# Complete hand-synchronised kernel for the gated cross-attention and MoE block: split-fp16 projections, lagged attention pipeline, on-chip routing, dense expert phase

A Trainium2 kernel in raw Bass, reviewed for correctness before it was run.

## The reference

~~~python
import numpy as np
import jax
import jax.numpy as jnp
def _softmax(x, axis=-1):
    return jax.nn.softmax(x, axis=axis)
def _gelu(x):
    return jax.nn.gelu(x, approximate=True)
def _silu(x):
    return jax.nn.silu(x)
def _sigmoid(x):
    return jax.nn.sigmoid(x)
def _layernorm(x, axis=-1, eps=1e-05):
    m = jnp.mean(x, axis=axis, keepdims=True)
    v = jnp.var(x, axis=axis, keepdims=True)
    return (x - m) / jnp.sqrt(v + eps)
def _scatter_add(tgt, idx, src, axis=0):
    return tgt.at[idx].add(src)
def _segment_sum(src, seg, n):
    return jax.ops.segment_sum(src, seg, n)
kernel_name = 'mk_flamingo_gated_d1_seqx_r8_ee8ec2'
def setup_inputs(seed: int=0):
    np.random.seed(seed)
    _w = jnp.asarray
    def _rec_inputs():
        import jax
        import jax.numpy as jnp
        _rk = jax.random.key(seed)
        x = -0.0002928 + 1 * jax.random.normal(jax.random.fold_in(_rk, 1), (32, 128, 128), jnp.float32)
        _lenS = 128 - jax.random.randint(jax.random.fold_in(_rk, 7), (32,), 0, max(1, 128 // 4) + 1, jnp.int32)
        _lenS2 = 128 - jax.random.randint(jax.random.fold_in(_rk, 8), (32,), 0, max(1, 128 // 4) + 1, jnp.int32)
        _ctx_1024P = jax.random.normal(jax.random.fold_in(_rk, 11), (32, 16, 128), jnp.float32)
        _ctx_1024c = jax.random.dirichlet(jax.random.fold_in(_rk, 511), 0.3 * jnp.ones((16,), jnp.float32), (32, 128))
        _ctx_1024t = jnp.einsum('bsk,bkd->bsd', _ctx_1024c, _ctx_1024P)
        _ctx_1024t = _ctx_1024t * jax.lax.rsqrt(jnp.mean(jnp.square(_ctx_1024t)) + 1e-12) * 0.953939
        ctx_1024 = 1.43633e-05 + 1.0001 * (_ctx_1024t + 0.3 * jax.random.normal(jax.random.fold_in(_rk, 611), (32, 128, 128), jnp.float32))
        _g = jax.random.normal(jax.random.fold_in(_rk, 9001), (2, 1), jnp.float32)
        _g = jnp.sign(_g) * jnp.maximum(jnp.abs(_g), 1.0) + (_g == 0) * 1.0
        g_xattn = _g[0]
        g_ffn = _g[1]
        return (x, ctx_1024, g_xattn, g_ffn)
    x, ctx_1024, g_xattn, g_ffn = _rec_inputs()
    def _L0_xattn_setup():
        import jax, jax.numpy as jnp
        import numpy as np
        D, H = (128, 16)
        DH = D // H
        def _split_heads(z):
            b, t, _ = z.shape
            return z.reshape(b, t, H, DH).transpose(0, 2, 1, 3)
        key = jax.random.key(seed)
        ks = jax.random.split(key, 11)
        b, t, ta = (2, 256, 1500)
        s = 1.0 / np.sqrt(D)
        return {'x': jax.random.normal(ks[0], (b, t, D), dtype=jnp.float32), 'xa': jax.random.normal(ks[1], (b, ta, D), dtype=jnp.float32), 'Wqkv': jax.random.normal(ks[2], (D, 3 * D), dtype=jnp.float32) * s, 'bqkv': jax.random.normal(ks[3], (3 * D,), dtype=jnp.float32) * 0.01, 'Wqkv_aux': jax.random.normal(ks[4], (D, 3 * D), dtype=jnp.float32) * s, 'bqkv_aux': jax.random.normal(ks[5], (3 * D,), dtype=jnp.float32) * 0.01, 'Wo': jax.random.normal(ks[6], (D, D), dtype=jnp.float32) * s, 'bo': jax.random.normal(ks[7], (D,), dtype=jnp.float32) * 0.01, 'g': jnp.zeros((H,), dtype=jnp.float32)}
    _L0_xattn_all = _L0_xattn_setup()
    _L0_xattn_in = {k: v for k, v in _L0_xattn_all.items() if k in ('Wqkv', 'bqkv', 'Wqkv_aux', 'bqkv_aux', 'Wo', 'bo', 'g')}
    del _L0_xattn_all
    def _L0_ffn_setup():
        import jax, jax.numpy as jnp
        import numpy as np
        B, S, H = (2, 256, 128)
        E, F, K = (64, 64, 8)
        G, TG = (8, 4)
        SCALE = 2.5
        F_SH = 64
        def _gate(x, gate_w, gate_bias):
            scores = jax.nn.sigmoid(x @ gate_w.T)
            sc = scores + gate_bias[None, :]
            T = x.shape[0]
            group_scores = jax.lax.top_k(sc.reshape(T, G, E // G), 2)[0].sum(-1)
            _, gidx = jax.lax.top_k(group_scores, TG)
            gmask = jnp.zeros((T, G), sc.dtype).at[jnp.arange(T)[:, None], gidx].set(1.0)
            smask = jnp.repeat(gmask, E // G, axis=1)
            masked = jnp.where(smask > 0, sc, -jnp.inf)
            _, tidx = jax.lax.top_k(masked, K)
            tw = jnp.take_along_axis(scores, tidx, axis=1)
            tw = tw / (tw.sum(-1, keepdims=True) + 1e-20)
            return (tidx, tw * SCALE)
        key = jax.random.key(seed)
        ks = jax.random.split(key, 9)
        def w(k, shape, fan_in):
            return jax.random.normal(k, shape, jnp.float32) / np.float32(np.sqrt(fan_in))
        return {'hidden_states': jax.random.normal(ks[0], (B, S, H), jnp.float32), 'gate_w': w(ks[1], (E, H), H), 'gate_bias': jax.random.normal(ks[2], (E,), jnp.float32) * 0.01, 'We_gate': w(ks[3], (E, H, F), H), 'We_up': w(ks[4], (E, H, F), H), 'We_down': w(ks[5], (E, F, H), F), 'Ws_gate': w(ks[6], (H, F_SH), H), 'Ws_up': w(ks[7], (H, F_SH), H), 'Ws_down': w(ks[8], (F_SH, H), F_SH)}
    _L0_ffn_all = _L0_ffn_setup()
    _L0_ffn_in = {k: v for k, v in _L0_ffn_all.items() if k in ('gate_w', 'gate_bias', 'We_gate', 'We_up', 'We_down', 'Ws_gate', 'Ws_up', 'Ws_down')}
    del _L0_ffn_all
    return {'x': x, 'ctx_1024': ctx_1024, 'g_xattn': g_xattn, 'g_ffn': g_ffn, 'L0_xattn_Wqkv': _L0_xattn_in['Wqkv'], 'L0_xattn_bqkv': _L0_xattn_in['bqkv'], 'L0_xattn_Wqkv_aux': _L0_xattn_in['Wqkv_aux'], 'L0_xattn_bqkv_aux': _L0_xattn_in['bqkv_aux'], 'L0_xattn_Wo': _L0_xattn_in['Wo'], 'L0_xattn_bo': _L0_xattn_in['bo'], 'L0_xattn_g': _L0_xattn_in['g'], 'L0_ffn_gate_w': _L0_ffn_in['gate_w'], 'L0_ffn_gate_bias': _L0_ffn_in['gate_bias'], 'L0_ffn_We_gate': _L0_ffn_in['We_gate'], 'L0_ffn_We_up': _L0_ffn_in['We_up'], 'L0_ffn_We_down': _L0_ffn_in['We_down'], 'L0_ffn_Ws_gate': _L0_ffn_in['Ws_gate'], 'L0_ffn_Ws_up': _L0_ffn_in['Ws_up'], 'L0_ffn_Ws_down': _L0_ffn_in['Ws_down']}
def reference(x, ctx_1024, g_xattn, g_ffn, L0_xattn_Wqkv, L0_xattn_bqkv, L0_xattn_Wqkv_aux, L0_xattn_bqkv_aux, L0_xattn_Wo, L0_xattn_bo, L0_xattn_g, L0_ffn_gate_w, L0_ffn_gate_bias, L0_ffn_We_gate, L0_ffn_We_up, L0_ffn_We_down, L0_ffn_Ws_gate, L0_ffn_Ws_up, L0_ffn_Ws_down):
    import jax
    import jax.numpy as jnp
    def _L0_xattn_ref(x, xa, Wqkv, bqkv, Wqkv_aux, bqkv_aux, Wo, bo, g):
        import jax, jax.numpy as jnp
        import numpy as np
        D, H = (128, 16)
        DH = D // H
        def _split_heads(z):
            b, t, _ = z.shape
            return z.reshape(b, t, H, DH).transpose(0, 2, 1, 3)
        qkv = x @ Wqkv + bqkv
        qkv_a = xa @ Wqkv_aux + bqkv_aux
        q, k, v = (_split_heads(c) for c in jnp.split(qkv, 3, axis=-1))
        qa, ka, va = (_split_heads(c) for c in jnp.split(qkv_a, 3, axis=-1))
        scale = 1.0 / jnp.sqrt(jnp.float32(DH))
        dots = jnp.einsum('bhqd,bhkd->bhqk', q, k) * scale
        dots_aux = jnp.einsum('bhqd,bhkd->bhqk', q, ka) * scale
        p = jax.nn.softmax(dots, axis=-1)
        pa = jax.nn.softmax(dots_aux, axis=-1)
        h_main = jnp.einsum('bhqk,bhkd->bhqd', p, v)
        h_aux = jnp.einsum('bhqk,bhkd->bhqd', pa, va)
        gate = jax.nn.sigmoid(g).reshape(1, H, 1, 1)
        out = h_main * (1.0 - gate) + h_aux * gate
        b, _, t, _ = out.shape
        out = out.transpose(0, 2, 1, 3).reshape(b, t, H * DH)
        return out @ Wo + bo
    def _L0_ffn_ref(hidden_states, gate_w, gate_bias, We_gate, We_up, We_down, Ws_gate, Ws_up, Ws_down):
        import jax, jax.numpy as jnp
        import numpy as np
        B, S, H = (2, 256, 128)
        E, F, K = (64, 64, 8)
        G, TG = (8, 4)
        SCALE = 2.5
        F_SH = 64
        def _gate(x, gate_w, gate_bias):
            scores = jax.nn.sigmoid(x @ gate_w.T)
            sc = scores + gate_bias[None, :]
            T = x.shape[0]
            group_scores = jax.lax.top_k(sc.reshape(T, G, E // G), 2)[0].sum(-1)
            _, gidx = jax.lax.top_k(group_scores, TG)
            gmask = jnp.zeros((T, G), sc.dtype).at[jnp.arange(T)[:, None], gidx].set(1.0)
            smask = jnp.repeat(gmask, E // G, axis=1)
            masked = jnp.where(smask > 0, sc, -jnp.inf)
            _, tidx = jax.lax.top_k(masked, K)
            tw = jnp.take_along_axis(scores, tidx, axis=1)
            tw = tw / (tw.sum(-1, keepdims=True) + 1e-20)
            return (tidx, tw * SCALE)
        b, s, h = hidden_states.shape
        x = hidden_states.reshape(-1, h).astype(jnp.float32)
        tidx, tw = _gate(x, gate_w, gate_bias)
        T = x.shape[0]
        w_dense = jnp.zeros((T, E), tw.dtype).at[jnp.arange(T)[:, None], tidx].add(tw)
        def body(acc, ws):
            wg, wu, wdn, cw = ws
            hmid = jax.nn.silu(x @ wg) * (x @ wu)
            return (acc + cw[:, None] * (hmid @ wdn), None)
        y, _ = jax.lax.scan(body, jnp.zeros_like(x), (We_gate, We_up, We_down, w_dense.T))
        y = y.reshape(b, s, h)
        shared = jax.nn.silu(hidden_states @ Ws_gate) * (hidden_states @ Ws_up) @ Ws_down
        return y + shared
    x = x + jnp.tanh(g_xattn[0]) * _L0_xattn_ref(_layernorm(x, axis=-1), ctx_1024, L0_xattn_Wqkv, L0_xattn_bqkv, L0_xattn_Wqkv_aux, L0_xattn_bqkv_aux, L0_xattn_Wo, L0_xattn_bo, L0_xattn_g)
    x = x + jnp.tanh(g_ffn[0]) * _L0_ffn_ref(_layernorm(x, axis=-1), L0_ffn_gate_w, L0_ffn_gate_bias, L0_ffn_We_gate, L0_ffn_We_up, L0_ffn_We_down, L0_ffn_Ws_gate, L0_ffn_Ws_up, L0_ffn_Ws_down)
    return x
_drawn_inputs = setup_inputs
def setup_inputs(seed=0):
    import zlib
    import numpy as np
    out = dict(_drawn_inputs(seed))
    spreads = {'L0_xattn_g': (0.0, 0.1)}
    factors = {}
    for name, (base, spread) in spreads.items():
        noise = np.random.default_rng([zlib.crc32(name.encode()), seed]).standard_normal(out[name].shape)
        drawn = base * np.exp(spread * noise) if base else spread * noise
        out[name] = jnp.asarray(drawn.astype(out[name].dtype))
    for name, factor in factors.items():
        out[name] = (out[name] * factor).astype(out[name].dtype)
    return out
~~~

## The kernel

A first version; none has passed the check yet.

The kernel runs the whole block on one core: layernorm, self and auxiliary attention with a per-head gate, output projection, second layernorm, grouped top-k routing, all 64 experts and the shared expert. Most projections use fp16 high and low halves, so three fast products stand in for an fp32 one. The softmax maximum enters the transposed score product as two extra contraction rows. Work is emitted slot by slot into per-engine queues, each instruction waits on tokens of earlier ones, and the eight PSUM banks and the large query buffers are reused by the expert phase.

~~~python
from contextlib import ExitStack
import numpy as np
import concourse.bass as bass
from concourse import mybir
P = 128
NB = 32
NS = 8
NTOK = NB * P
SCALE = float(1.0 / np.sqrt(8.0))
MDIV = 16.0
EPS = 1e-5
BIG = 1.0e30
LAG = 2
ALU = mybir.AluOpType
ACT = mybir.ActivationFunctionType
F32 = mybir.dt.float32
F16 = mybir.dt.float16
AX_X = mybir.AxisListType.X
class Sem:
    def __init__(self, handle):
        self.h = handle
        self.n = 0
class Queue:
    def __init__(self):
        self.q = []
        self.reached = {}
    def wait(self, toks):
        for t in toks:
            if t is None:
                continue
            s, v = t
            if self.reached.get(id(s), 0) < v:
                self.reached[id(s)] = v
                self._w(s.h, v)
    def _w(self, h, v):
        self.q.append(lambda e: e.wait_ge(h, v))
    def put(self, fn, after=(), sig=None, by=1):
        self.wait(after)
        if sig is None:
            self.q.append(fn)
            return None
        sig.n += by
        h = sig.h
        self.q.append(lambda e: fn(e).then_inc(h, by))
        return (sig, sig.n)
    def play(self, e):
        for fn in self.q:
            fn(e)
class Ops:
    def __init__(self):
        self.pe, self.act, self.dve, self.pool, self.sp = Queue(), Queue(), Queue(), Queue(), Queue()
    def mm(self, out, lhsT, rhs, start=True, stop=True, after=(), sig=None):
        return self.pe.put(lambda e: e.matmul(out, lhsT, rhs, start=start, stop=stop), after, sig)
    def tr(self, out, in_, ident, after=(), sig=None):
        return self.pe.put(lambda e: e.transpose(out, in_, ident), after, sig)
    def actf(self, out, in_, func, bias=0.0, scale=1.0, after=(), sig=None):
        return self.act.put(lambda e: e.activation(out, in_, func, bias=bias, scale=scale), after, sig)
    def acopy(self, out, in_, after=(), sig=None):
        return self.act.put(lambda e: e.copy(out, in_), after, sig)
    def copy(self, q, out, in_, after=(), sig=None):
        return q.put(lambda e: e.tensor_copy(out, in_), after, sig)
    def tt(self, q, out, a, b, op, after=(), sig=None):
        return q.put(lambda e: e.tensor_tensor(out, a, b, op), after, sig)
    def ts(self, q, out, a, s1, s2, op0, op1, after=(), sig=None):
        if s2 is None:
            return q.put(lambda e: e.tensor_scalar(out, a, s1, None, op0), after, sig)
        return q.put(lambda e: e.tensor_scalar(out, a, s1, s2, op0, op1), after, sig)
    def stt(self, out, a, s, b, op0, op1, after=(), sig=None):
        return self.dve.put(lambda e: e.scalar_tensor_tensor(out, a, s, b, op0, op1), after, sig)
    def red(self, out, in_, op, after=(), sig=None):
        return self.dve.put(lambda e: e.tensor_reduce(out, in_, AX_X, op), after, sig)
    def recip(self, out, in_, after=(), sig=None):
        return self.dve.put(lambda e: e.reciprocal(out, in_), after, sig)
    def memset(self, q, out, v, after=(), sig=None):
        return q.put(lambda e: e.memset(out, v), after, sig)
    def dma(self, q, out, in_, after=(), sig=None):
        return q.put(lambda e: e.dma_start(out, in_), after, sig, by=16)
def bc(ap, shape):
    return ap.to_broadcast(shape)
def program(nc, x, ctxT, wA, wO, wG, wSd, cols, row, wEg, wEu, wEd, consts, out):
    o = Ops()
    PE, AC, DV, PL, SP = o.pe, o.act, o.dve, o.pool, o.sp
    with ExitStack() as st:
        def sb(name, shape, dt=F32):
            return st.enter_context(nc.sbuf_tensor(name, shape, dt))
        def sem(name):
            return Sem(st.enter_context(nc.semaphore(name)))
        pe_w = sem("pe_w")
        pe_s = sem("pe_s")
        pe_st = sem("pe_st")
        pe_pv = sem("pe_pv")
        ac_w = sem("ac_w")
        ac_e = sem("ac_e")
        dv_w = sem("dv_w")
        dv_m = sem("dv_m")
        pl_w = sem("pl_w")
        wstage = sb("wstage", [P, 640 + P + 192 + P])
        WG = sb("WG", [P, 2, 4096], F16)
        wst = [sb(f"wst{i}", [P, 512]) for i in range(2)]
        cst = sb("cst", [P, P])
        wAh = sb("wAh", [P, 640], F16)
        wAl = sb("wAl", [P, 640], F16)
        wOh = sb("wOh", [P, P], F16)
        wOl = sb("wOl", [P, P], F16)
        wGh = sb("wGh", [P, 192], F16)
        wGl = sb("wGl", [P, 192], F16)
        wSh = sb("wSh", [64, P], F16)
        wSl = sb("wSl", [64, P], F16)
        colT = sb("colT", [P, 8])
        rowT = sb("rowT", [1, 210])
        bcT = sb("bcT", [P, 210])
        gcol = sb("gcol", [P, 4])
        cB = sb("cB", [P, P])
        TBO = sb("TBO", [P, P])
        TT = sb("TT", [P, 2])
        G2 = sb("G2", [P, 16, 2])
        ones = sb("ones", [1, P])
        small = sb("small", [P, 32])
        ident = cst[:, 0:P]
        XS = [sb(f"XS{i}", [P, 4, P]) for i in range(4)]
        CX = [sb(f"CX{i}", [P, 512]) for i in range(2)]
        CT = [sb(f"CT{i}", [P, 2, 512], F16) for i in range(3)]
        XN = sb("XN", [P, 4, P])
        XT = [sb(f"XT{i}", [P, 2, 512], F16) for i in range(3)]
        F = [sb(f"F{i}", [P, 512]) for i in range(2)]
        HL = [sb(f"HL{i}", [P, 2, 512], F16) for i in range(3)]
        QB = [sb(f"QB{i}", [P, 4, 4, 512], F16) for i in range(2)]
        KP = [[sb(f"KP{i}_{a}", [P, 4, 512], F16) for a in range(2)] for i in range(2)]
        mrow = sb("mrow", [1, 512], F16)
        M = [sb(f"M{i}", [P, 32]) for i in range(2)]
        mT = [sb(f"mT{i}", [32, P], F16) for i in range(2)]
        V = [sb(f"V{i}", [P, 16, 2, 32]) for i in range(2)]
        E = [sb(f"E{i}", [P, 512]) for i in range(5)]
        OP = [sb(f"OP{i}", [P, 512]) for i in range(2)]
        R = [sb(f"R{i}", [P, 16, 2]) for i in range(2)]
        RG = [sb(f"RG{i}", [P, 16, 2]) for i in range(2)]
        NR = [sb(f"NR{i}", [P, 16, 2, 8]) for i in range(2)]
        O = [sb(f"O{i}", [P, 4, P]) for i in range(2)]
        OF = sb("OF", [P, 512])
        OT = sb("OT", [P, 2, 512], F16)
        XB = sb("XB", [P, 4, P])
        X1 = sb("X1", [P, NB, P])
        st1 = sb("st1", [P, 4, 6])
        mv1 = sb("mv1", [P, 4, 2])
        rs1 = sb("rs1", [P, 4])
        st2 = sb("st2", [P, 4, 6])
        mv2 = sb("mv2", [P, 4, 2])
        rs2 = sb("rs2", [P, 4])
        mh = sb("mh", [P, 4])
        X2 = sb("X2", [P, 4, P])
        XF = sb("XF", [P, 512])
        X2T = sb("X2T", [P, NS, 2, 512], F16)
        EX = sb("EX", [P, 4, 64])
        EX1 = sb("EX1", [P, 4, 64])
        SG = sb("SG", [P, 4, 64])
        SC = sb("SC", [P, 4, 64])
        H4 = sb("H4", [P, 4, 8, 4])
        L4 = sb("L4", [P, 4, 8, 4])
        H2 = sb("H2", [P, 4, 8, 2])
        T2a = sb("T2a", [P, 4, 8, 2])
        T2b = sb("T2b", [P, 4, 8, 2])
        L2 = sb("L2", [P, 4, 8, 2])
        H1 = sb("H1", [P, 4, 8])
        T1a = sb("T1a", [P, 4, 8])
        T1b = sb("T1b", [P, 4, 8])
        L1 = sb("L1", [P, 4, 8])
        GS = sb("GS", [P, 4, 12])
        GR = sb("GR", [P, 4, 12])
        G8 = sb("G8", [P, 4, 8])
        PN = sb("PN", [P, 4, 8])
        MS = sb("MS", [P, 4, 64])
        M8 = sb("M8", [P, 4, 8])
        MR = sb("MR", [P, 4, 64])
        WS = sb("WS", [P, 4, 64])
        sm = sb("sm", [P, 4])
        sr = sb("sr", [P, 4])
        CW = sb("CW", [P, NB, 64])
        ps = [st.enter_context(nc.psum_tensor(f"ps{i}", [P, 512], F32)) for i in range(8)]
        psS, psT, psO, psA, psC, psV = ps[0:2], ps[2:4], ps[4], ps[5], ps[6], ps[7]
        psD = psA
        s_w = sem("s_w")
        s_wst = [sem(f"s_wst{i}") for i in range(2)]
        o.dma(SP, wstage[:, 0:640], wA, sig=s_w)
        o.dma(SP, wstage[:, 640:768], wO, sig=s_w)
        o.dma(SP, wstage[:, 768:960], wG, sig=s_w)
        o.dma(SP, cst[:, :], consts, sig=s_w)
        o.dma(SP, colT[:, :], cols, sig=s_w)
        o.dma(SP, wstage[0:64, 960:1088], wSd, sig=s_w)
        w_in = o.dma(SP, rowT[:, :], row, sig=s_w)
        s_x = [sem(f"s_x{i}") for i in range(4)]
        s_c = [sem(f"s_c{i}") for i in range(2)]
        x_in, c_in = {}, {}
        x_done, cx_done = {}, {}
        def load(s):
            x_in[s] = o.dma(SP, XS[s % 4][:, :, :], x[4 * s:4 * s + 4].rearrange("b t d -> t b d"),
                            after=[x_done.get(s - 4)], sig=s_x[s % 4])
            c_in[s] = o.dma(SP, CX[s % 2][:, :], ctxT[:, 512 * s:512 * s + 512],
                            after=[cx_done.get(s - 2)], sig=s_c[s % 2])
        load(0)
        load(1)
        wh = o.acopy(wAh[:, :], wstage[:, 0:640], after=[w_in], sig=ac_w)
        wl = o.tt(DV, wAl[:, :], wstage[:, 0:640], wAh[:, :], ALU.subtract, after=[w_in, wh], sig=dv_w)
        wA_ok = [wh, wl]
        woh = o.acopy(wOh[:, :], wstage[:, 640:768], sig=ac_w)
        wgh = o.acopy(wGh[:, :], wstage[:, 768:960], sig=ac_w)
        wol = o.tt(PL, wOl[:, :], wstage[:, 640:768], wOh[:, :], ALU.subtract, after=[w_in, woh], sig=pl_w)
        wgl = o.tt(PL, wGl[:, :], wstage[:, 768:960], wGh[:, :], ALU.subtract, after=[wgh], sig=pl_w)
        wO_ok, wG_ok = [woh, wol], [wgh, wgl]
        wsh = o.acopy(wSh[:, :], wstage[0:64, 960:1088], sig=ac_w)
        wsl = o.tt(PL, wSl[:, :], wstage[0:64, 960:1088], wSh[:, :], ALU.subtract, after=[wsh], sig=pl_w)
        wS_ok = [wsh, wsl]
        for i in range(2):
            v_z = o.memset(PL, V[i][:, :, :, :], 0.0, sig=pl_w)
            v_z = o.memset(PL, V[i][:, :, 0, 8:9], 1.0, after=[v_z], sig=pl_w)
            v_z = o.memset(PL, V[i][:, :, 1, 17:18], 1.0, after=[v_z], sig=pl_w)
        m_c = o.memset(PL, mrow[:, :], -MDIV, sig=pl_w)
        for i in range(2):
            for a in range(2):
                pad_z = o.memset(DV, KP[i][a][:, :, :], 0.0, sig=dv_w)
            pad_z = o.memset(DV, QB[i][:, :, :, :], 0.0, sig=dv_w)
        on1 = o.memset(PL, ones[:, :], 1.0, sig=pl_w)
        gs_c = o.memset(PL, GS[:, :, 8:12], BIG, sig=pl_w)
        mh_c = o.memset(PL, mh[:, :], -0.5, sig=pl_w)
        s_mc = sem("s_mc")
        for i in range(2):
            for a in range(2):
                m_const = o.dma(SP, KP[i][a][96 + a:97 + a, :, :], bc(mrow[:, :].unsqueeze(1), [1, 4, 512]),
                                after=[m_c, pad_z], sig=s_mc)
        t = o.mm(psD[:, 0:210], ones[:, :], rowT[:, :], after=[w_in, on1], sig=pe_w)
        bct = o.copy(DV, bcT[:, :], psD[:, 0:210], after=[t], sig=dv_w)
        a1 = o.actf(TT[:, :], bcT[:, 208:210], ACT.Tanh, after=[bct], sig=ac_w)
        a2 = o.actf(small[:, 0:16], bcT[:, 192:208], ACT.Exp, scale=-1.0, after=[bct], sig=ac_w)
        a3 = o.actf(gcol[:, 0:1], colT[:, 5:6], ACT.Exp, scale=-1.0, after=[w_in], sig=ac_w)
        d = o.ts(DV, small[:, 0:16], small[:, 0:16], 1.0, None, ALU.add, None, after=[a2], sig=dv_w)
        d2 = o.ts(DV, gcol[:, 0:1], gcol[:, 0:1], 1.0, None, ALU.add, None, after=[a3], sig=dv_w)
        g1 = o.recip(G2[:, :, 1], small[:, 0:16], after=[d], sig=dv_w)
        d3 = o.recip(gcol[:, 1:2], gcol[:, 0:1], after=[d2], sig=dv_w)
        g_ok = o.ts(DV, G2[:, :, 0], G2[:, :, 1], -1.0, 1.0, ALU.mult, ALU.add, after=[g1], sig=dv_w)
        d4 = o.tt(DV, gcol[:, 2:3], colT[:, 4:5], colT[:, 3:4], ALU.subtract, after=[w_in], sig=dv_w)
        d5 = o.stt(gcol[:, 3:4], gcol[:, 2:3], gcol[:, 1:2], colT[:, 3:4], ALU.mult, ALU.add,
                   after=[d3, d4], sig=dv_w)
        d6 = o.copy(DV, cB[:, :], bc(gcol[:, 3:4], [P, P]), after=[d5], sig=dv_w)
        t = o.mm(psD[:, 0:P], cB[:, :], wstage[:, 640:768], stop=False, after=[d6, bct], sig=pe_w)
        t = o.mm(psD[:, 0:P], ones[:, :], rowT[:, 0:P], start=False, after=[], sig=pe_w)
        tbo = o.ts(DV, TBO[:, :], psD[:, 0:P], TT[:, 0:1], None, ALU.mult, None, after=[t, a1], sig=dv_w)
        psD_free = [tbo]
        bias64 = bcT[:, 128:192]
        free = {"A": psD_free, "C": [], "V": []}
        pad_ok, xt_ok, ct_ok = {}, {}, {}
        s_pad = [sem(f"s_pad{i}") for i in range(2)]
        s_pada = [sem(f"s_pada{i}") for i in range(2)]
        last_st = {}
        last_s = {}
        last_v = {}
        hl_used = {}
        def split(psum, fbuf, hi, lo, after, ffree):
            a = o.acopy(fbuf, psum, after=after + ffree, sig=ac_w)
            b = o.acopy(hi, fbuf, after=[a] + after, sig=ac_w)
            c = o.tt(PL, lo, fbuf, hi, ALU.subtract, after=[a, b], sig=pl_w)
            return a, b, c
        def front(s):
            X, CXs, xt, ct = XS[s % 4], CX[s % 2], XT[s % 3], CT[s % 3]
            st_ = {}
            reuse_v = [last_v.get(4 * s - 9)]
            def stats(b):
                def f():
                    st_["st", b] = o.dve.put(lambda e: e.bn_stats(st1[:, b, :], X[:, b, :]), [x_in[s], rs_done.get(s - 1)], dv_w)
                return f
            def aggr(b):
                def f():
                    st_["mv"] = o.dve.put(lambda e: e.bn_aggr(mv1[:, b, :], st1[:, b, :]), [st_["st", b]], dv_w)
                return f
            def rstd():
                t = o.ts(PL, rs1[:, :], mv1[:, :, 1], EPS, None, ALU.add, None, after=[st_["mv"], xn_done.get(s - 1)], sig=pl_w)
                st_["rs"] = o.tt(PL, rs1[:, :], rs1[:, :], mh[:, :], ALU.pow, after=[t, mh_c], sig=pl_w)
            def norm(b):
                def f():
                    t = o.ts(DV, XN[:, b, :], X[:, b, :], mv1[:, b, 0:1], rs1[:, b:b + 1], ALU.subtract, ALU.mult,
                             after=[st_["rs"], xtr_done.get(s - 1)], sig=dv_w)
                    st_["xn"] = xn_done[s] = rs_done[s] = t
                return f
            def ctx():
                h = o.acopy(ct[:, 0, :], CXs[:, :], after=[c_in[s]] + reuse_v, sig=ac_w)
                l = o.tt(PL, ct[:, 1, :], CXs[:, :], ct[:, 0, :], ALU.subtract, after=[c_in[s], h] + reuse_v, sig=pl_w)
                cx_done[s] = l
                ct_ok[s] = [h, l]
            def xtr(h):
                def f():
                    for b in (2 * h, 2 * h + 1):
                        t = o.tr(psA[:, 128 * b:128 * b + 128], XN[:, b, :], ident,
                                 after=[st_["xn"], w_in] + free["A"], sig=pe_w)
                    st_["t"] = xtr_done[s] = t
                return f
            def xts():
                a, b, c = split(psA[:, :], F[0][:, :], xt[:, 0, :], xt[:, 1, :], [st_["t"]] + reuse_v, [f_free[0]])
                free["A"] = [a]
                f_free[0] = c
                xt_ok[s] = [b, c]
            def proj(k):
                src = xt if k < 2 else ct
                c0 = (0, 128, 384)[k]
                def f():
                    w = wA_ok + (xt_ok[s] if k < 2 else ct_ok[s]) + free["A"]
                    o.mm(psA[:, :], wAh[:, c0:c0 + P], src[:, 0, :], stop=False, after=w)
                    o.mm(psA[:, :], wAh[:, c0:c0 + P], src[:, 1, :], start=False, stop=False)
                def f2():
                    st_["t"] = o.mm(psA[:, :], wAl[:, c0:c0 + P], src[:, 0, :], start=False, sig=pe_w)
                def g():
                    i = 1 - k % 2
                    w = [st_["t"], w_in]
                    a = o.actf(F[i][:, :], psA[:, :], ACT.Identity, bias=colT[:, k:k + 1], after=w + [f_free[i]], sig=ac_w)
                    hlw = [hl_used.get(k)]
                    b = o.acopy(HL[k][:, 0, :], F[i][:, :], after=[a] + hlw, sig=ac_w)
                    free["A"] = [a]
                    c = o.tt(PL, HL[k][:, 1, :], F[i][:, :], HL[k][:, 0, :], ALU.subtract, after=[a, b] + hlw, sig=pl_w)
                    f_free[i] = c
                    w = [b, c]
                    st_["w", k] = w
                def move(p, j):
                    def f():
                        hl = ((0, 0, 1), (0, 1, 0), (0, 1, 0))[k][p]
                        w = [last_st[4 * s - 5]] if s >= 2 else [pad_z]
                        if k == 0:
                            t = o.dma(SP, QB[s % 2][32 * p + 8 * j:32 * p + 8 * j + 8, :, j, :],
                                      HL[k][32 * j:32 * j + 32, hl, :], after=st_["w", k] + w, sig=s_pad[s % 2])
                        else:
                            t = o.dma(SP, KP[s % 2][k - 1][32 * p:32 * p + 32, :, :], HL[k][:, hl, :],
                                      after=st_["w", k] + w, sig=(s_pad if k == 1 else s_pada)[s % 2])
                        hl_used[k] = t
                        pad_ok[s, k == 2] = t
                    return f
                return f, f2, g, [move(p, j) for p in range(3) for j in (range(4) if k == 0 else (0,))]
            pr = [proj(k) for k in range(3)]
            plan = [(1 + b // 2, stats(b)) for b in range(4)] + [(3, aggr(b)) for b in range(4)] + [(4, rstd), (5, ctx)]
            plan += [(7 + b // 2, norm(b)) for b in range(4)] + [(10, xtr(0)), (11, xtr(1)), (12, xts)]
            for k in range(3):
                plan += [(15 + 3 * k + i, pr[k][i]) for i in range(3)]
            plan += [(19 + i // 2, m) for i, m in enumerate(pr[0][3] + pr[1][3] + pr[2][3])]
            return plan
        rs_done, xn_done, xtr_done, f_free = {}, {}, {}, [None, None]
        smax = {}
        m_ok = {}
        nS = [0]
        s_m = [sem(f"s_m{i}") for i in range(2)]
        mt_free = {}
        def score(b, g, a):
            s, q = divmod(b, 4)
            Q, K = QB[s % 2], KP[s % 2][a]
            n = nS[0]
            nS[0] += 1
            bank = psS[n % 2]
            for j in range(4):
                t = o.mm(bank[:, 128 * j:128 * j + 128], Q[0:96, g, j, 128 * q:128 * q + 128],
                         K[0:96, g, 128 * q:128 * q + 128],
                         after=[pad_ok[s, a == 1], smax.get(n - 2)], sig=pe_s if j == 3 else None)
            last_s[b] = t
            smax[n] = o.red(M[b % 2][:, 16 * a + 4 * g:16 * a + 4 * g + 4], bank[:, :].rearrange("p (j k) -> p j k", j=4),
                            ALU.max, after=[t, mt_free.get(b - 2)], sig=dv_m)
        v_ok, pv_ok, eo, nT = {}, {}, {}, [0]
        pvq = []
        def vproj(b):
            c = {}
            w0 = b >= 0
            m = b + 1
            def f(a):
                def f():
                    if w0:
                        s, q = divmod(b, 4)
                        sl = slice(128 * q, 128 * q + 128)
                        src, c0 = ((XT[s % 3], 256), (CT[s % 3], 512))[a]
                        w = wA_ok + (xt_ok[s] if a == 0 else ct_ok[s]) + free["V"]
                        d = psV[:, 128 * a:128 * a + 128]
                        o.mm(d, src[:, 0, sl], wAh[:, c0:c0 + P], stop=False, after=w)
                        o.mm(d, src[:, 1, sl], wAh[:, c0:c0 + P], start=False, stop=False)
                        c["t"] = last_v[b] = o.mm(d, src[:, 0, sl], wAl[:, c0:c0 + P], start=False, sig=pe_w)
                    if a == 1 and m < NB:
                        c["t"] = mt_free[m] = o.tr(psV[0:32, 256:384], M[m % 2][:, :], ident,
                                                   after=[smax[8 * m + 7], w_in] + free["V"], sig=pe_w)
                return f
            def g():
                if m < NB:
                    s, q = divmod(m, 4)
                    t = o.actf(mT[m % 2][:, :], psV[0:32, 256:384], ACT.Copy, scale=1.0 / MDIV,
                               after=[c["t"], m_ok.get(m - 2)], sig=ac_w)
                    m_ok[m] = o.dma(SP, QB[s % 2][96:98, :, :, 128 * q:128 * q + 128], mT[m % 2][:, :],
                                    after=[t, pad_z, last_st[4 * s - 5] if s >= 2 else None], sig=s_m[m % 2])
                if w0:
                    for a in range(2):
                        dst = V[b % 2][:, :, a, 9 * a:9 * a + 8]
                        t = o.acopy(dst, psV[:, 128 * a:128 * a + 128].rearrange("p (h r) -> p h r", h=16),
                                    after=[c["t"], v_z, pv_ok.get(b - 2)], sig=ac_w)
                    v_ok[b] = t
                free["V"] = [t]
            return [(6, f(0)), (8, f(1)), (9, g)]
        pv_free = [None]
        def pv(b, g, a, n):
            for j in range(4):
                t = o.mm(psO[32 * j:32 * j + 32, 128 * g:128 * g + 128], V[b % 2][:, 4 * g + j, a, :],
                         E[n % 5][:, 128 * j:128 * j + 128], start=a == 0, stop=a == 1,
                         after=[eo[n], v_ok[b], pv_free[0]], sig=pe_pv if j == 3 else None)
            e_free[n] = t
            if (g, a) == (3, 1):
                pv_ok[b] = t
                op_ok[b] = pv_free[0] = o.acopy(OP[b % 2][:, :], psO[:, :], after=[t, op_free.get(b - 2)], sig=ac_w)
        e_free, op_free, op_ok, o_ok = {}, {}, {}, {}
        def tscore(b, g, a):
            s, q = divmod(b, 4)
            Q, K = QB[s % 2], KP[s % 2][a]
            n = nT[0]
            nT[0] += 1
            bank = psT[n % 2]
            sl = slice(128 * q, 128 * q + 128)
            t = o.mm(bank[:, :], K[0:98, g, sl], Q[0:98, g, :, sl], after=[m_ok[b], m_const, eo.get(n - 2)], sig=pe_st)
            last_st[b] = t
            eo[n] = o.actf(E[n % 5][:, :], bank[:, :], ACT.Exp, scale=SCALE, after=[t, e_free.get(n - 5)], sig=ac_e)
            k = n % 8
            for _ in range(0 if k == 2 else 2 if k == 4 else 1):
                if len(pvq) >= 2:
                    pv(*pvq.pop(0))
            pvq.append((b, g, a, n))
        def otail(b):
            s, q = divmod(b, 4)
            c = {}
            def g(k):
                def f():
                    for i in (2 * k, 2 * k + 1):
                        t = o.tr(psC[:, 128 * i:128 * i + 128], OP[b % 2][:, 128 * i:128 * i + 128], ident,
                                 after=[op_ok[b]] + free["C"], sig=pe_w)
                    c["t"] = op_free[b] = t
                return f
            pT = psC[:, :].rearrange("p (h c) -> p h c", h=16)
            def h():
                c["r"] = o.recip(R[b % 2][:, :, :], pT[:, :, 8:18:9], after=[c["t"], c_rg.get(b - 2)], sig=dv_w)
                c["rg"] = o.tt(PL, RG[b % 2][:, :, :], R[b % 2][:, :, :], G2[:, :, :], ALU.mult,
                               after=[c["r"], g_ok, c_nr.get(b - 2)], sig=pl_w)
                c_rg[b] = c["rg"]
            def k():
                src = pT[:, :, 0:18].rearrange("p h (a r) -> p h a r", a=2)[:, :, :, 0:8]
                t = o.tt(DV, NR[b % 2][:, :, :, :], src, bc(RG[b % 2][:, :, :].unsqueeze(3), [P, 16, 2, 8]), ALU.mult,
                         after=[c["rg"], o_ok.get(b - 2)], sig=dv_w)
                c_nr[b] = t
                free["C"] = [t]
                c["n"] = t
            def l():
                dst = O[s % 2][:, q, :].rearrange("p (h r) -> p h r", h=16)
                n4 = NR[b % 2]
                o_ok[b] = o.tt(DV, dst, n4[:, :, 0, :], n4[:, :, 1, :], ALU.add,
                               after=[c["n"], otr_done.get(s - 2)], sig=dv_w)
            return [(3, g(0)), (4, g(1)), (5, h), (6, k), (7, l)]
        c_rg, c_nr, otr_done = {}, {}, {}
        of_free, x2_done, xf_free, cw_ok, x1_ok, x2t_ok = [None], {}, [None], {}, {}, {}
        rt = {}
        def tail(s):
            c = {}
            Xs = XS[s % 4]
            def xb():
                c["xb"] = o.tt(PL, XB[:, :, :], Xs[:, :, :], bc(TBO[:, :].unsqueeze(1), [P, 4, P]), ALU.add,
                               after=[x_in[s], tbo, x1_ok.get(s - 1)], sig=pl_w)
            def otr(h):
                def f():
                    for b in (2 * h, 2 * h + 1):
                        t = o.tr(psD[:, 128 * b:128 * b + 128], O[s % 2][:, b, :], ident,
                                 after=[o_ok[4 * s + 3]] + free["A"], sig=pe_w)
                    c["t"] = otr_done[s] = t
                return f
            def ots():
                a, b, d = split(psD[:, :], OF[:, :], OT[:, 0, :], OT[:, 1, :], [c["t"], y_done.get(s - 1)], [of_free[0]])
                free["A"] = [a]
                of_free[0] = d
                c["ot"] = [b, d]
            def y(h):
                def f():
                    for b in (2 * h, 2 * h + 1):
                        d = psD[:, 128 * b:128 * b + 128]
                        sl = slice(128 * b, 128 * b + 128)
                        o.mm(d, OT[:, 0, sl], wOh[:, :], stop=False, after=c["ot"] + wO_ok + free["A"])
                        o.mm(d, OT[:, 1, sl], wOh[:, :], start=False, stop=False)
                        t = o.mm(d, OT[:, 0, sl], wOl[:, :], start=False, sig=pe_w)
                    c["t"] = y_done[s] = t
                return f
            def x1():
                t = o.stt(X1[:, 4 * s:4 * s + 4, :].rearrange("p b d -> p (b d)"), psD[:, :], TT[:, 0:1],
                          XB[:, :, :].rearrange("p b d -> p (b d)"), ALU.mult, ALU.add, after=[c["t"], c["xb"]], sig=dv_w)
                x1_ok[s] = t
                x_done[s] = c["xb"]
                free["A"] = [t]
            def stats(b):
                def f():
                    c["st", b] = o.dve.put(lambda e: e.bn_stats(st2[:, b, :], X1[:, 4 * s + b, :]), [x1_ok[s]], dv_w)
                return f
            def aggr(b):
                def f():
                    c["mv"] = o.dve.put(lambda e: e.bn_aggr(mv2[:, b, :], st2[:, b, :]), [c["st", b]], dv_w)
                return f
            def rstd():
                t = o.ts(PL, rs2[:, :], mv2[:, :, 1], EPS, None, ALU.add, None, after=[c["mv"]], sig=pl_w)
                c["rs"] = o.tt(PL, rs2[:, :], rs2[:, :], mh[:, :], ALU.pow, after=[t], sig=pl_w)
            def norm(b):
                def f():
                    c["x2"] = o.ts(DV, X2[:, b, :], X1[:, 4 * s + b, :], mv2[:, b, 0:1], rs2[:, b:b + 1],
                                   ALU.subtract, ALU.mult, after=[c["rs"], x2tr.get(s - 1)], sig=dv_w)
                return f
            def xtr(h):
                def f():
                    for b in (2 * h, 2 * h + 1):
                        t = o.tr(psD[:, 128 * b:128 * b + 128], X2[:, b, :], ident, after=[c["x2"]] + free["A"], sig=pe_w)
                    c["t"] = x2tr[s] = t
                return f
            def xts():
                a, b, d = split(psD[:, :], XF[:, :], X2T[:, s, 0, :], X2T[:, s, 1, :], [c["t"]], [xf_free[0]])
                free["A"] = [a]
                xf_free[0] = d
                x2t_ok[s] = [b, d]
            def logits():
                for b in range(4):
                    d = psD[:, 64 * b:64 * b + 64]
                    sl = slice(128 * b, 128 * b + 128)
                    o.mm(d, X2T[:, s, 0, sl], wGh[:, 0:64], stop=False, after=x2t_ok[s] + wG_ok + free["A"])
                    o.mm(d, X2T[:, s, 1, sl], wGh[:, 0:64], start=False, stop=False)
                    t = o.mm(d, X2T[:, s, 0, sl], wGl[:, 0:64], start=False, sig=pe_w)
                c["t"] = t
            def expl():
                c["ex"] = o.actf(EX[:, :, :].rearrange("p b c -> p (b c)"), psD[:, 0:256], ACT.Exp, scale=-1.0,
                                 after=[c["t"], rt.get("ex")], sig=ac_w)
                free["A"] = [c["ex"]]
            def r1():
                t = o.ts(PL, EX1[:, :, :], EX[:, :, :], 1.0, None, ALU.add, None, after=[c["ex"], rt.get("sg")], sig=pl_w)
                rt["ex"] = t
                c["e1"] = t
            def r2(b):
                def f():
                    c["sg"] = o.recip(SG[:, b, :], EX1[:, b, :], after=[c["e1"], rt.get("ws")], sig=dv_w)
                    rt["sg"] = c["sg"]
                return f
            def r2b():
                c["sc"] = o.tt(DV, SC[:, :, :], SG[:, :, :], bc(bias64.unsqueeze(1), [P, 4, 64]), ALU.add,
                               after=[c["sg"], bct, rt.get("msk")], sig=dv_w)
            sc = SC[:, :, :].rearrange("p b (g i) -> p (b g) i", g=8)
            h4, l4, h2, ta, tb, l2 = [tl[:, :, :, :].rearrange("p b g i -> p (b g) i") for tl in (H4, L4, H2, T2a, T2b, L2)]
            h1, ua, ub, l1 = [tl[:, :, :].rearrange("p b g -> p (b g)") for tl in (H1, T1a, T1b, L1)]
            mx, mn = ALU.max, ALU.min
            def duel(name, out, a, b, op, *after):
                def f():
                    c[name] = o.tt(DV, out, a, b, op, after=[c[k] for k in after] + [rt.get("gs")], sig=dv_w)
                return f
            duels = [duel("h4", h4, sc[:, :, 0:4], sc[:, :, 4:8], mx, "sc"),
                     duel("l4", l4, sc[:, :, 0:4], sc[:, :, 4:8], mn, "sc"),
                     duel("h2", h2, h4[:, :, 0:2], h4[:, :, 2:4], mx, "h4"),
                     duel("ta", ta, h4[:, :, 0:2], h4[:, :, 2:4], mn, "h4"),
                     duel("tb", tb, l4[:, :, 0:2], l4[:, :, 2:4], mx, "l4"),
                     duel("l2", l2, ta, tb, mx, "ta", "tb"),
                     duel("h1", h1, h2[:, :, 0], h2[:, :, 1], mx, "h2"),
                     duel("ua", ua, h2[:, :, 0], h2[:, :, 1], mn, "h2"),
                     duel("ub", ub, l2[:, :, 0], l2[:, :, 1], mx, "l2"),
                     duel("l1", l1, ua, ub, mx, "ua", "ub")]
            def gsum():
                c["gs"] = o.tt(DV, GS[:, :, 0:8], H1[:, :, :], L1[:, :, :], ALU.add, after=[c["h1"], c["l1"], gs_c, rt.get("gr")],
                               sig=dv_w)
                rt["gs"] = c["gs"]
            def gmax(b):
                def f():
                    c["g8", b] = o.dve.put(lambda e: e.max(G8[:, b, :], GS[:, b, :]), [c["gs"]], dv_w)
                return f
            def gmark(b):
                def f():
                    c["gr"] = o.dve.put(lambda e: e.match_replace(GR[:, b, :], G8[:, b, :], GS[:, b, :], -BIG),
                                        [c["g8", b]], dv_w)
                    rt["gr"] = c["gr"]
                return f
            def pen():
                c["pn"] = o.ts(DV, PN[:, :, :], GR[:, :, 0:8], -BIG, -BIG, ALU.not_equal, ALU.mult, after=[c["gr"]], sig=dv_w)
            def mask():
                c["ms"] = o.tt(DV, MS[:, :, :].rearrange("p b (g i) -> p (b g) i", g=8),
                               SC[:, :, :].rearrange("p b (g i) -> p (b g) i", g=8),
                               bc(PN[:, :, :].rearrange("p b g -> p (b g)").unsqueeze(2), [P, 32, 8]), ALU.add,
                               after=[c["pn"]], sig=dv_w)
                rt["msk"] = c["ms"]
            def emax(b):
                def f():
                    c["m8", b] = o.dve.put(lambda e: e.max(M8[:, b, :], MS[:, b, :]), [c["ms"]], dv_w)
                return f
            def emark(b):
                def f():
                    c["mr"] = o.dve.put(lambda e: e.match_replace(MR[:, b, :], M8[:, b, :], MS[:, b, :], -2.0 * BIG),
                                        [c["m8", b]], dv_w)
                return f
            def w1():
                c["ws"] = o.stt(WS[:, :, :].rearrange("p b c -> p (b c)"), MR[:, :, :].rearrange("p b c -> p (b c)"),
                                -2.0 * BIG, SG[:, :, :].rearrange("p b c -> p (b c)"), ALU.is_equal, ALU.mult,
                                after=[c["mr"]], sig=dv_w)
                rt["ws"] = c["ws"]
            def w2():
                c["sm"] = o.red(sm[:, :], WS[:, :, :], ALU.add, after=[c["ws"]], sig=dv_w)
            def w3():
                c["sm"] = o.ts(DV, sm[:, :], sm[:, :], 0.4, 0.4e-20, ALU.mult, ALU.add, after=[c["sm"]], sig=dv_w)
            def w4():
                c["sr"] = o.recip(sr[:, :], sm[:, :], after=[c["sm"]], sig=dv_w)
            def w5():
                cw_ok[s] = o.tt(DV, CW[:, 4 * s:4 * s + 4, :], WS[:, :, :], bc(sr[:, :].unsqueeze(2), [P, 4, 64]), ALU.mult,
                                after=[c["sr"]], sig=dv_w)
            b4 = range(4)
            plan = [(0, xb), (0, otr(0)), (1, otr(1)), (2, ots), (5, y(0)), (6, y(1)), (7, x1)]
            plan += [(8 + b // 2, stats(b)) for b in b4] + [(10, aggr(b)) for b in b4] + [(11, rstd)]
            plan += [(13 + b // 2, norm(b)) for b in b4] + [(15, xtr(0)), (16, xtr(1)), (17, xts)]
            plan += [(21, logits), (22, expl), (22, r1)] + [(24 + b, r2(b)) for b in b4] + [(28, r2b)]
            plan += [(29 + i, d) for i, d in enumerate(duels)] + [(39, gsum)]
            plan += [(40 + b // 2, gmax(b)) for b in b4] + [(42 + b // 2, gmark(b)) for b in b4] + [(44, pen), (45, mask)]
            plan += [(46 + b // 2, emax(b)) for b in b4] + [(48 + b // 2, emark(b)) for b in b4]
            return plan + [(50, w1), (51, w2), (52, w3), (53, w4), (54, w5)]
        y_done, x2tr = {}, {}
        WU, WD = [QB[i][:, :, :, :].rearrange("p a b c -> p (a b c)").rearrange("p (h c) -> p h c", h=2) for i in range(2)]
        wst_used, we_ok = {}, []
        def wload(i):
            k, c = divmod(i, 8)
            src = (wEg, wEu, wEd)[k][:, 512 * c:512 * c + 512]
            return o.dma(SP, wst[i % 2][:, :], src, after=[wst_used.get(i - 2)], sig=s_wst[i % 2])
        def wsplit(i):
            k, c = divmod(i, 8)
            dst = [(WG, WU, WD)[k][:, p, :] for p in range(2)]
            sl = slice(512 * c, 512 * c + 512)
            h = o.acopy(dst[0][:, sl], wst[i % 2][:, :], after=[w_got[i], last_st.get(NB - 1)], sig=ac_w)
            wst_used[i] = o.tt(PL, dst[1][:, sl], wst[i % 2][:, :], dst[0][:, sl], ALU.subtract, after=[w_got[i], h], sig=pl_w)
            we_ok[:] = [h, wst_used[i]]
        w_got = {}
        due = {}
        def at(slot, plan):
            for d, f in plan:
                due.setdefault(slot + d, []).append(f)
        for d, f in front(0):
            f()
        order = [(g, a) for g in range(4) for a in range(2)]
        for s in range(1, NS):
            if s + 1 < NS:
                at(32 * (s - 1), [(0, (lambda s: lambda: load(s))(s + 1))])
            at(32 * (s - 1), [(0, (lambda s: lambda: at(32 * (s - 1), front(s)))(s))])
        at(0, [(d, f) for d, f in vproj(-1)])
        for b in range(NB):
            at(8 * (b + LAG - 1), vproj(b))
            at(8 * (b + LAG + 1), otail(b))
        for s in range(NS):
            at(8 * (4 * s + LAG + 5), tail(s))
        for i in range(8):
            at(8 + 20 * i, [(0, (lambda i: lambda: w_got.__setitem__(i, wload(i)))(i)), (5, (lambda i: lambda: wsplit(i))(i))])
        slot = 0
        while due or slot < 8 * (NB + LAG):
            g, a = order[slot % 8]
            bS, bT = slot // 8, slot // 8 - LAG
            if bS < NB:
                score(bS, g, a)
            if 0 <= bT < NB:
                tscore(bT, g, a)
            elif pvq:
                pv(*pvq.pop(0))
            while due.get(slot):
                due[slot].pop(0)()
            due.pop(slot, None)
            slot += 1
        psG, psU, psH, psY = ps[0:2], ps[2:4], ps[4:6], ps[6:8]
        SS, HC = E[0:3], [F[0], F[1], OF]
        HT = [HL[0], HL[1], HL[2]]
        YO = [XN[:, 0, :], XN[:, 1, :]]
        ax = [cw_ok[NS - 1], x1_ok[NS - 1], hl_used[0], hl_used[2], f_free[0], f_free[1], of_free[0], e_free[max(e_free)]]
        ss_ok, hm_ok, hc_ok, ht_hi, ht_lo, up_ok, tr_ok, dn_ok, y_ok = {}, {}, {}, {}, {}, {}, {}, {}, {}
        s_out = [sem(f"s_out{i}") for i in range(2)]
        o_out = {}
        blocks = [(t, g) for t in range(NB) for g in range(9)]
        def up(n):
            t, g = blocks[n]
            s, q = divmod(t, 4)
            xh, xl = X2T[:, s, 0, 128 * q:128 * q + 128], X2T[:, s, 1, 128 * q:128 * q + 128]
            w = x2t_ok[s] + we_ok + [hm_ok.get(n - 2)] + (ax if n < 2 else [])
            for k, bank in ((0, psG[n % 2]), (1, psU[n % 2])):
                if g < 8:
                    d = bank[:, :]
                    wh, wl = [(WG, WU)[k][:, p, 512 * g:512 * g + 512] for p in range(2)]
                else:
                    d = bank[:, 0:64]
                    wh, wl = wGh[:, 64 + 64 * k:128 + 64 * k], wGl[:, 64 + 64 * k:128 + 64 * k]
                o.mm(d, xh, wh, stop=False, after=w)
                o.mm(d, xh, wl, start=False, stop=False)
                up_ok[n, k] = o.mm(d, xl, wh, start=False, sig=pe_w)
        def mid(n):
            t, g = blocks[n]
            c = 512 if g < 8 else 64
            ss_ok[n] = o.actf(SS[n % 3][:, 0:c], psG[n % 2][:, 0:c], ACT.Silu, after=[up_ok[n, 0], hm_ok.get(n - 3)] + ax, sig=ac_w)
            hm_ok[n] = hc_ok[n] = o.tt(DV, HC[n % 3][:, 0:c], SS[n % 3][:, 0:c], psU[n % 2][:, 0:c], ALU.mult,
                                       after=[up_ok[n, 1], ss_ok[n], tr_ok.get(n - 3)] + ax, sig=dv_w)
            if g < 8:
                v = HC[n % 3][:, :].rearrange("p (e f) -> p e f", e=8)
                hc_ok[n] = o.tt(PL, v, v, bc(CW[:, t, 8 * g:8 * g + 8].unsqueeze(2), [P, 8, 64]), ALU.mult,
                                after=[hm_ok[n]] + ax, sig=pl_w)
        def turn(n):
            t, g = blocks[n]
            bank = psH[n % 2]
            w = [hc_ok[n], ht_lo.get(n - 2)]
            if g < 8:
                for i in range(4):
                    tr_ok[n] = o.tr(bank[:, 128 * i:128 * i + 128], HC[n % 3][:, 128 * i:128 * i + 128], ident, after=w, sig=pe_w)
                v, hi, lo = bank[:, :], HT[n % 3][:, 0, :], HT[n % 3][:, 1, :]
            else:
                tr_ok[n] = o.tr(bank[0:64, 0:128], HC[n % 3][:, 0:64], ident, after=w, sig=pe_w)
                v, hi, lo = bank[0:64, 0:128], HT[n % 3][0:64, 0, 0:128], HT[n % 3][0:64, 1, 0:128]
            ht_hi[n] = o.acopy(hi, v, after=[tr_ok[n], dn_ok.get(n - 3)], sig=ac_w)
            ht_lo[n] = o.tt(DV, lo, v, hi, ALU.subtract, after=[ht_hi[n]], sig=dv_w)
        def down(n):
            t, g = blocks[n]
            d = psY[t % 2][:, 0:P]
            w = [ht_hi[n], ht_lo[n], y_ok.get(t - 2)]
            if g < 8:
                for i in range(4):
                    hh, hl = HT[n % 3][:, 0, 128 * i:128 * i + 128], HT[n % 3][:, 1, 128 * i:128 * i + 128]
                    sl = slice(128 * (4 * g + i), 128 * (4 * g + i) + 128)
                    o.mm(d, hh, WD[:, 0, sl], start=g == 0 and i == 0, stop=False, after=w)
                    o.mm(d, hh, WD[:, 1, sl], start=False, stop=False)
                    dn_ok[n] = o.mm(d, hl, WD[:, 0, sl], start=False, stop=False, sig=pe_w)
            else:
                hh, hl = HT[n % 3][0:64, 0, 0:P], HT[n % 3][0:64, 1, 0:P]
                o.mm(d, hh, wSh[:, :], start=False, stop=False, after=w + wS_ok)
                o.mm(d, hh, wSl[:, :], start=False, stop=False)
                dn_ok[n] = o.mm(d, hl, wSh[:, :], start=False, stop=True, sig=pe_w)
                y_ok[t] = o.stt(YO[t % 2], d, TT[:, 1:2], X1[:, t, :], ALU.mult, ALU.add,
                                after=[dn_ok[n], o_out.get(t - 2)], sig=dv_w)
                o_out[t] = o.dma(SP, out[t], YO[t % 2], after=[y_ok[t]], sig=s_out[t % 2])
        for i in range(8, 24):
            w_got[i] = wload(i)
            if i >= 9:
                wsplit(i - 1)
        wsplit(23)
        N = len(blocks)
        for n in range(N + 3):
            if n < N:
                up(n)
                mid(n)
            if 1 <= n < N + 1:
                turn(n - 1)
            if 2 <= n < N + 2:
                down(n - 2)
        SP.wait([o_out[NB - 1], o_out[NB - 2]])
        with nc.Block() as block:
            @block.sync
            def _(e):
                SP.play(e)
            @block.gpsimd
            def _(e):
                PL.play(e)
            @block.scalar
            def _(e):
                AC.play(e)
            @block.vector
            def _(e):
                DV.play(e)
            @block.tensor
            def _(e):
                PE.play(e)
def layout(inputs):
    I = {k: np.asarray(v) for k, v in inputs.items()}
    c = np.ascontiguousarray
    p = np.arange(128)
    j, r, g = p // 32, (p % 32) // 4, p % 4
    perm = (4 * g + j) * 8 + r
    W, Wa = I['L0_xattn_Wqkv'], I['L0_xattn_Wqkv_aux']
    b, ba = I['L0_xattn_bqkv'], I['L0_xattn_bqkv_aux']
    wA = np.concatenate([W[:, perm], W[:, 128 + perm], W[:, 256:384], Wa[:, 128 + perm], Wa[:, 256:384]], 1)
    gh = I['L0_xattn_g']
    z = np.zeros(128, np.float32)
    cols = np.stack([b[perm], b[128 + perm], ba[128 + perm], b[256:384], ba[256:384], np.repeat(gh, 8), z, z], 1)
    row = np.concatenate([I['L0_xattn_bo'], I['L0_ffn_gate_bias'], gh,
                          I['g_xattn'], I['g_ffn']])[None]
    wG = np.concatenate([I['L0_ffn_gate_w'].T, I['L0_ffn_Ws_gate'], I['L0_ffn_Ws_up']], 1)
    consts = np.eye(128, dtype=np.float32)
    return dict(
        x=c(I['x']), ctxT=c(I['ctx_1024'].reshape(4096, 128).T), wA=c(wA), wO=c(I['L0_xattn_Wo']), wG=c(wG),
        wSd=c(I['L0_ffn_Ws_down']), cols=c(cols), row=c(row),
        wEg=c(I['L0_ffn_We_gate'].transpose(1, 0, 2).reshape(128, 4096)),
        wEu=c(I['L0_ffn_We_up'].transpose(1, 0, 2).reshape(128, 4096)),
        wEd=c(I['L0_ffn_We_down'].reshape(32, 128, 128).transpose(1, 0, 2).reshape(128, 4096)),
        consts=c(consts))
_ORDER = ["x", "ctxT", "wA", "wO", "wG", "wSd", "cols", "row", "wEg", "wEu", "wEd", "consts"]
def kernel(**inputs):
    import concourse.bacc as _bacc
    from concourse import mybir as _mybir
    from concourse.bass_utils import run_bass_kernel_spmd as _run
    laid = layout(inputs)
    nc = _bacc.Bacc("TRN2", target_bir_lowering=False, num_devices=1)
    arrays, args = {}, []
    for name in _ORDER:
        a = laid[name]
        arrays[f"in_{name}_dram"] = a
        args.append(nc.dram_tensor(f"in_{name}_dram", a.shape, _mybir.dt.from_np(a.dtype), kind="ExternalInput").ap())
    args.append(nc.dram_tensor("out_0_dram", (NB, P, P), F32, kind="ExternalOutput").ap())
    program(nc, *args)
    r = _run(nc, [arrays], core_ids=[0])
    return r.results[0]["out_0_dram"]
~~~

## The check

The check is the build for the chip, then a run in the instruction-level simulator with its race detector on. The run must end, and the outputs must be finite and agree with the reference within bounds. The ways it can end:

A. it passes
B. a data race: two accesses to the same memory (SBUF, PSUM or DRAM) that nothing orders, a PSUM bank conflict among them
C. a semaphore race: a wait that different increments can meet, or an increment or clear that is not ordered with a wait and can change what the wait sees
D. deadlock or hang: instructions wait on each other for ever, whether the build finds the cycle, the simulator stops, or the run times out
E. NaN or inf turns up in an output or on the way
F. wrong values: finite, but they differ from the reference by more than the check allows
G. a read of memory that was never written or still holds another tile's data, or an access out of bounds
H. the build refuses the kernel: no space, an operand or instruction that the hardware rules do not allow, or a check of the builder such as low-precision accumulation
I. the chip stops the program with an error

## The review, before the run

**Deadlock.** `Queue.put` returns a token only for an instruction already queued, and each wait names such a token. Global emission order is therefore a valid execution order, and no cycle can form. The remaining danger is a `.get()` that returns None where a dependency is real, so the slots need counting.

**Slot arithmetic.**
- `vproj(b)` copies V at slot 8b+17. The first `pv` of b runs at 8b+19 and the last at 8b+25. `otail(b)` starts transposing at 8b+27.
- `o_ok[4s+3]` is set at 32s+55, and `otr(0)` runs at 32s+56.
- `x_done[s-4]` is recorded at 32s-65, and `load(s)` asks for it at 32s-64. This is one slot of margin, but it holds.
- `last_st[4*s-5]` is complete at 32s-17, and the moves that overwrite `QB`/`KP` start at 32s-13.
- `e_free.get(n-5)` is always set, because `pv` trails `tscore` by at most three.

**PSUM.** `psA` and `psD` are one bank. Modulo 32, tail uses slots 24–31, 7–9 and 13–14, and front uses 10–12 and 15–23. The users do not overlap, and `free["A"]` chains them. `psV`, `psC` and `psO` are guarded by `free["V"]`, `free["C"]` and `pv_free`. In `turn`, DVE reads the bank only after `ht_hi`, so ACT and DVE never share it.

**Accumulation groups.** In `pv` the four j outputs lie in four quadrants. Each (g, a=0) start is closed by (g, a=1) before the next g starts. The PSUM page makes the clear per bank and quadrant, so nothing is lost. Elsewhere, groups sharing a bank close before the next opens.

**Semaphores.** Compute semaphores have one incrementing engine each. `s_w` and `s_mc` are awaited only at their totals. `s_pad` carries 15 moves, or 240 per block. `hl_used[0]` names 192 of those, an intermediate count. PE has already waited for 240 in `score` before the projection that ACT waits on, so all increments are ordered before that wait. The other DMA semaphores have one transfer in flight.

**Reuse in the expert phase.** `WU`/`WD` alias `QB`, and the splits wait on `last_st.get(NB - 1)`. `SS`, `HC`, `HT` and `YO` alias `E`, `F`/`OF`, `HL` and `XN`. `ax` with `cw_ok[NS - 1]` follows every earlier reader. The depth-3 rings wait on `hm_ok`, `tr_ok` and `dn_ok` of n-3.

**Layouts.** Row 32j+4r+g holds head 4g+j, element r, so folding 32 rows into [8, 4] gives (r, g), and folding 128 into [32, 4] gives (j r, g). M's column 16a+4g+j matches `QB[96:98, g, j]`. Rows 96 and 97 multiply -16 by m/16. V columns 8 and 17 are ones and become the denominators. The value biases pass through softmax and are folded into `TBO`.

**Routing.** Four BIG pads make the top 8 equal four pads plus four groups. Then `match_replace` marks eight experts, and 0.4 in the denominator gives the 2.5 scale.

**Uninitialised reads.** `QB`, `KP` and `V` are fully cleared first. The half-filled `wstage` columns are read only on partitions 0–63.

**Numerics.** The dropped low-by-low term is about 2^-22. A near-tie in routing could flip a token, but few are expected. Rounding the maximum to fp16 shifts numerator and denominator alike.

**Space.** The SBUF tensors sum to 212,248 bytes per partition. The SBUF page leaves 224 − 16, about 208 KiB. This fits with about 600 bytes over, which covers 32-byte padding but not 128-byte padding.

**Least trust.** The builder's limits come first: that thin margin, `psO[32 * j:32 * j + 32, ...]` at partition 96, the folding DMAs whose two sides differ in shape, and the `8:18:9` slice. The TensorE page lists column position 96 as legal, and the element counts of both DMA sides agree. After that comes the `s_pad` count of 192.

A 57%, B 7%, C 4%, D 3%, E 2%, F 8%, G 3%, H 14%, I 2%

Forecast: A

## The result

The version passed the check.

## Why

The check passed. No earlier try and no run with a part left out is shown, so what follows is read from the code.

**No cycle.** `put` returns `(sig, sig.n)` only after queuing an instruction, and `after` takes such tokens. Emission order is therefore itself a legal execution order. The exposed side is the lookups with `.get()`: a token recorded too late comes back as None, which `wait` skips, or, where the key is reused as in `hl_used.get(k)`, as an older token.

**Three of those lookups, recounted, hit where they must.**
- `load(s)` runs at slot 32s-64 with `after=[x_done.get(s - 4)]`. `x1` of s-4 records that token at 32(s-4)+63 = 32s-65, one slot earlier. Recorded two slots later, the DMA into `XS[s % 4]` would have lost this wait on the `xb` read.
- `front(s)` takes `last_v.get(4 * s - 9)` at slot 32s-32. The value projection of block 4s-9 records it at 32s-56, so the ring of three `XT` and `CT` buffers is guarded.
- `tscore` takes `e_free.get(n - 5)`, and `pv` trails by at most three scores, so five `E` buffers are enough.

**One bank, two users.** `psD = psA` is shared by projections and tail. Modulo 32, tail uses slots 24–31, 7–9 and 13–14; front uses 10–12 and 15–23. `free["A"]` is replaced only when a user evacuates the bank. Had a plan moved one slot so that one user began inside the other, it would have taken the older token and let PE overwrite data not yet copied out.

**Accumulation.** In `pv`, `start=a == 0` opens four j outputs in four quadrants of `psO`. The (g, 1) call closes each before the next g opens. The PSUM page of the Trainium skill says a start clears bits per bank and quadrant, not data, so the finished columns of earlier g survive. Two g open together would have lost partial sums.

**An intermediate semaphore count.** `s_pad[s % 2]` gets 15 moves, 240 for each `s`, and `hl_used[0]` stops at 192. Alone, a `KP` move could help meet that. PE, however, waits for 240 through `pad_ok[s, a == 1]` in `score` at slot 32s. The next projection of Q, whose token ACT needs, is emitted at 32s+15 and 32s+16. All 240 are thus ordered before ACT's write. Without that chain the wait would have been ambiguous.

**Aliases.** `WU` and `WD` lie over `QB`. Their splits are emitted after the main loop, so `last_st.get(NB - 1)` is a real token. The first eight chunks find None there, but go to `WG`, a tensor of its own. In the expert phase `up` waits on `hm_ok.get(n - 2)`, and DVE reads `psH` only after `ht_hi[n]`, so ACT and DVE do not meet in that bank.

**Values.** Row 32j+4r+g matches the [8, 4] fold in `move`. Rows 96 and 97 subtract the same maximum from numerator and denominator. The four `BIG` pads leave four groups in the top eight.

**Space.** The SBUF tensors sum to 212,248 bytes per partition and were accepted.

**Not settled.** The pass does not say how close the values were to the bound, whether any token was routed differently, or how much space the allocator had left. Every broken variant above is not run.

## On a chip

The ScalarE page reports `Exp` off by up to 165 units in the last place on trn2, and this kernel feeds `Exp` into the routing scores, so a near-tie between experts could fall differently on a chip; whether the simulator models that error is not shown. Nothing shown covers a chip run of this kernel.

## The review in hindsight

The forecast was right. The step that decided it was counting slots for several of the lookups that may return None, after showing that emission order rules out a cycle. The one-slot margin on `x_done[s-4]` and the slots of the shared `psA` bank were worked out with numbers, and both recount correctly. The intermediate count of 192 on `s_pad` was found and closed through PE's wait for 240, not waved off.

One statement is wrong, though harmless: "The other DMA semaphores have one transfer in flight." `s_pada` carries the three moves of k = 2 together. It is safe because every later user reads `pad_ok[s, True]` or `hl_used[2]` after the third move has been emitted, and so waits for the total.

The space sum of 212,248 bytes is correct. The review left the padding rule open; the build accepted the allocation.

## What to carry to other kernels

In a hand-scheduled kernel that looks up dependency tokens by key, compute the slot at which each token is recorded and the slot at which it is read; a lookup that returns nothing silently drops the wait. When several DMAs share a semaphore, list every value that is awaited and check which increments can meet it, those of DMAs issued later included: a value short of all that may be in flight can be ambiguous without another chain that orders the increments, as PE's wait for 240 does here. For a PSUM bank with two users, check that neither starts between the other's first write and its evacuation.
